# A change to a kernel

A Trainium2 kernel in raw Bass for eight cores. Each change is traced through the code before it is run; then its result is given, and at the end why.

## The inputs

From the reference program:

~~~python
kernel_name = 'mk_xattn_ffn_d1_seqx_r4_6da7fd'
~~~

The reference program's inputs, by name, type and shape, before any split over the cores:

~~~text
x: float32 [16, 256, 512]
ctx_2048: float32 [16, 256, 512]
mask_Bx1x2048_fk1: float32 [16, 1, 512]
L0_xattn_Wq: float32 [256, 256]
L0_xattn_bq: float32 [256]
L0_xattn_Wk: float32 [256, 256]
L0_xattn_bk: float32 [256]
L0_xattn_Wv: float32 [256, 256]
L0_xattn_bv: float32 [256]
L0_ffn_lut: float32 [16]
L0_ffn_gate_idx: int32 [1376, 512]
L0_ffn_up_idx: int32 [1376, 512]
L0_ffn_down_idx: int32 [512, 1376]
~~~

## The kernel

This version passes the check below. Parts that the changes do not touch are left out, as marked.

~~~python
import math
from contextlib import ExitStack
import concourse.bass as bass
from concourse import mybir
ALU = mybir.AluOpType
ACT = mybir.ActivationFunctionType
X = mybir.AxisListType.X
F32 = mybir.dt.float32
F16 = mybir.dt.float16
BF16 = mybir.dt.bfloat16
F32R = mybir.dt.float32r
I32 = mybir.dt.int32
U32 = mybir.dt.uint32
U16 = mybir.dt.uint16
F8 = mybir.dt.float8e4
P = 128
CORES = 8
BATCHES, C, T = 16, 256, 512
B = BATCHES // CORES
H, D = 16, 16
INTER, LUT = 1376, 16
# ... lines 22 to 25 left out
WCOLS = DOWN0 + IT * T
Q = 32
LQ = LUT // 4
GROUP = 512
GROUPS = -(-WCOLS // GROUP)
LOOKS = 2 * GROUPS
# ... lines 32 to 38 stand in the diff
SLOTS = 3
QPART = (0, 0, 1)
# ... lines 41 to 47 stand in the diff
KMASK = (0, 1, 0, 1)
MAXROW = 4 * 14 + EXTRA
HIGH = 0xFFFFF000
# ... lines 51 to 56 left out
STEPS = 16
PAIRS = 2
TURNS = PAIRS * STEPS
# ... lines 60 to 73 stand in the diff
    if b == 0 and m < len(FIRST_STEPS):
        made += [("step", b, n) for n in FIRST_STEPS[m]]
    elif m + LEAD < TURNS:
# ... lines 77 to 90 stand in the diff
BY_DVE = [e for e in RING if e[0] not in ("ks", "qs")]
def looks_at(b, m):
    return [n for n in range(LOOKS) if LOOK_TURN[n] == b * TURNS + m]
# ... lines 94 to 100 stand in the diff
    return spread_turn(k // 2) - 2 + k % 2
def wait(eng, sem, value):
    if value > 0:
        eng.wait_ge(sem, value)
def settle(eng, sem):
    eng.sem_inc(sem, 1)
# ... lines 107 to 113 stand in the diff
    with ExitStack() as keep:
        w = keep.enter_context(nc.sbuf_tensor("w", [P, 2, WCOLS], F16))
# ... lines 116 to 124 stand in the diff
    def sb_in(some, name, shape, dt=F32):
        return some.enter_context(nc.sbuf_tensor(name, shape, dt))
    def sem(name):
        return st.enter_context(nc.semaphore(name))
    qs = sb("qs", [P, 2, 4, T])
    ks = sb("ks", [P, 2, 4, T])
    vt = sb("vt", [P, 2, 2, 4, 8, DW])
    with ExitStack() as early:
        zero = sb_in(early, "zero", [P, 4, T])
# ... lines 134 to 148 stand in the diff
    diag = sb("diag", [P, 2, LQ, Q], F16)
    eye = sb("eye", [P, Q])
    weight = sb("weight", [P, 2])
    bits16 = sb("bits16", [P, 2], U16)
    lut_q = sb("lut_q", [P, 3, LQ])
    pick = sb("pick", [P, 4])
    picked = sb("picked", [P, LQ, 4])
# ... lines 156 to 161 stand in the diff
    mv = sb("mv", [P, 2, 2])
# ... lines 163 to 166 left out
    mt = sb("mt", [16, 2, 2, P])
# ... lines 168 to 195 left out
    with ExitStack() as some:
        ps_s = some.enter_context(nc.psum_tensor("ps_s", [P, 2 * RINGS, 512], F32))
        ps_j = some.enter_context(nc.psum_tensor("ps_j", [P, 512], F32))
        ps_t = some.enter_context(nc.psum_tensor("ps_t", [P, 2, 512], F32))
        ps_o = some.enter_context(nc.psum_tensor("ps_o", [P, 512], F32))
# ... lines 201 to 207 left out
    bias_in = sem("bias_in")
# ... lines 209 to 211 left out
    ring_out = sem("ring_out")
    ring_act = sem("ring_act")
    hold_done = sem("hold_done")
# ... lines 215 to 219 left out
    mask_in = sem("mask_in")
    mrow_out = sem("mrow_out")
    blank_out = sem("blank_out")
    blank_rdy = sem("blank_rdy")
    ones_set = sem("ones_set")
    sel_rdy = sem("sel_rdy")
    mparts_rdy = sem("mparts_rdy")
    ident_rdy = sem("ident_rdy")
# ... lines 228 to 233 stand in the diff
    mb_in = sem("mb_in")
    idx_in = [sem("idx_in%d" % r) for r in range(IDXS)]
# ... lines 236 to 239 left out
    xn_rdy = sem("xn_rdy")
# ... lines 241 to 246 stand in the diff
    mask_set = [sem("mask_set%d" % s) for s in range(4)]
    t_done = sem("t_done")
# ... lines 249 to 254 stand in the diff
    tm_in = sem("tm_in")
# ... lines 256 to 284 left out
    def down_columns(n, t):
        return [slice(0, T)] if (n, t) != (NG - 1, GTT - 1) else [slice(0, T // 2), slice(T // 2, T)]
    NSTACK = 16 * 2 * SLOTS
    def by_dma(b, s):
# ... lines 289 to 295 stand in the diff
        if e in HELD:
            eng.wait_ge(hold_done, HELD.index(e) + 1)
        else:
            eng.wait_ge(ring_done, PLACE[e] + 1)
    def drained(eng, e):
        if e in HELD:
            eng.wait_ge(hold_out, HELD.index(e) + 1)
        elif e in BY_ACT:
            eng.wait_ge(ring_act, BY_ACT.index(e) + 1)
        else:
            eng.wait_ge(ring_out, BY_DVE.index(e) + 1)
    def parts_of(name, b, half):
        if (name, b, half) in HELD:
# ... lines 309 to 320 left out
    def spread_mask(eng, b, s):
        for side, dst in ((0, qs), (1, ks)):
            rows = mask_rows[bass.ds(b, 1), side, :, :].rearrange("o s t -> (o s) t")
            eng.dma_start(dst[EXTRA:P:4, s // 2, 2 * (s % 2):2 * (s % 2) + 2, :],
                          rows.unsqueeze(1).to_broadcast([2 * D, 2, T])).then_inc(mask_set[s], 16)
    def make_words(eng, k):
        j, at = k // 2, k % 2 * GROUP
        n = group_width(k)
        eng.wait_ge(idx_in[k % IDXS], 16 * (k // IDXS + 1))
        if j >= 2 and k % 2 == 0:
            eng.wait_ge(spread_in[j % REPS], 64 * (j // REPS))
        eng.activation(words[:, j % 2, at:at + n], idx_sb[:, k % IDXS, 0:n], ACT.Exp, scale=LN2).then_inc(words_rdy, 1)
    def cut_low(eng, e, cuts):
        low = parts_of(*e)[:, 1, :]
# ... lines 335 to 340 stand in the diff
            def load_rows(b):
                sp.dma_start(xn[:], x[bass.ds(b, 1), :, :].rearrange("o (p t) f -> p (o t) f", p=P)
                             ).then_inc(rows_in, 16)
            def load_context(b, par):
                sp.dma_start(cm[:], ctx[bass.ds(b, 1), :, :].rearrange("o (p t) f -> p (o t) f", p=P)
                             ).then_inc(ctx_in, 16)
                sp.dma_start(mb[:, par, :], mask[bass.ds(b, 1), 0, :].to_broadcast([P, T])).then_inc(mb_in, 16)
            def stack(b, s, readers):
                half, g2 = s // 2, s % 2
                for which, name in enumerate("kq" if b == 0 else "qk"):
                    dst, parts = {"q": (qs, QPART), "k": (ks, KPART)}[name]
                    src = parts_of(name, b, half)
                    sp.wait_ge(parts_rdy, b * 4 + 2 * half + which + 1)
                    settle(sp, settled)
                    wait(sp, t_done, readers)
                    for slot in range(SLOTS):
                        sp.dma_start(dst[slot:P:4, half, 2 * g2:2 * g2 + 2, :],
                                     src[64 * g2:64 * g2 + 64, parts[slot], :]).then_inc(stack_in[s], 16)
            def gather(b, s):
# ... lines 360 to 365 stand in the diff
                for i in range(4):
# ... lines 367 to 411 stand in the diff
                    if turn == 18 and last:
# ... lines 413 to 420 stand in the diff
            batches(body)
            gather(B, 0)
            for n in range(NG):
                if n + 1 < NG:
                    load_group(n + 1)
                for t in range(GTT):
                    for c, cols in enumerate(down_columns(n, t)):
                        sp.wait_ge(f_res_rdy, n * GTT + (t + 1) + c)
                        settle(sp, settled)
                        sp.dma_start(out[n, t * P:(t + 1) * P, cols], res[:, t, cols]).then_inc(f_stored[t], 16)
            sp.wait_ge(f_stored[0], 16 * NG)
            sp.wait_ge(f_stored[1], 16 * (NG + 1))
# ... lines 433 to 441 stand in the diff
                               pattern=[[-1, P]], channel_multiplier=1).then_inc(ident_rdy, 1)
            pool.dma_start(mask_sq[:], mask.rearrange("b o (j p) -> (b o j) p", p=P)).then_inc(mask_sq_in, 16)
# ... lines 444 to 446 left out
            for base, slot in ((SEL2, 0), (SEL2, 1), (SEL1, 0)):
# ... lines 448 to 454 stand in the diff
            pool.memset(vt[:, :, :, :, :, D:DW], 1.0).then_inc(ones_rdy, 1)
# ... lines 456 to 458 left out
            def load_indices(k):
                wait(pool, words_rdy, k - IDXS + 1)
                pool.dma_start(idx_sb[:, k % IDXS, 0:group_width(k)], idx[:, k * GROUP:k * GROUP + group_width(k)]
                               ).then_inc(idx_in[k % IDXS], 16)
# ... lines 463 to 466 left out
            def mask_values(b, par, half):
                drained(pool, ("v", b, half))
                drained(pool, ("mask", 0, 0))
                pool.tensor_tensor(vt[:, par, half, :, :, 0:D], vt[:, par, half, :, :, 0:D],
                                   mcol[:, b, :].unsqueeze(2).unsqueeze(3).to_broadcast([P, 4, 8, D]), ALU.mult
                                   ).then_inc(v_rdy, 1)
            pool.wait_ge(half_rdy, 1)
# ... lines 474 to 488 stand in the diff
                settle(pool, settled)
                pool.dma_start(den_rows[half, :, :].rearrange("h (c t) -> (h c) t", t=64),
                               rden[:, half, :]).then_inc(bounce, 16)
                wait(pool, stored, u * 16)
# ... lines 493 to 518 left out
            def load_tm(b, par):
                m8 = mask[bass.ds(b, 1), 0, :].rearrange("o (c t) -> o c t", t=64)
                pool.dma_start(tm[:, par, :], m8.to_broadcast([8, 8, 64])).then_inc(tm_in, 16)
            def body(b, par, last=False):
# ... lines 523 to 530 stand in the diff
                        settle(pool, settled)
                        spread_mask(pool, b + 1 if turn > 0 else b, s % 4)
# ... lines 533 to 552 left out
        def _(act):
            def raise_part(e):
                rows = rows_of(*e)
                drained(act, e)
                act.activation(rows[:, 0, :], rows[:, 1, :], ACT.Copy, scale=NEAREST).then_inc(raised, 1)
            def take_out(n, p2, before):
# ... lines 559 to 562 left out
                wait(act, gathered[p2], before * GATHER)
                act.activation(o_sb[:, p2, :], ps_o[:], ACT.Copy).then_inc(o_rdy, 1)
            def load_weight(name, half):
                w_sb, of = {"q": (wq_sb, wq), "k": (wk_sb, wk)}[name]
                cols = slice(half * P, (half + 1) * P)
                act.dma_start(w_sb[:, :, cols], of[:, cols].rearrange("(p k) o -> p k o", p=P)
                              ).then_inc(weight_in[(name, half)], 16)
# ... lines 570 to 585 stand in the diff
            load_weight("k", 1)
            load_weight("q", 1)
            act.dma_start(wv_sb[:], wv.rearrange("(p k) o -> p k o", p=P)).then_inc(wv_in, 16)
            act.dma_start(bv_b[:], bv.to_broadcast([P, C])).then_inc(bv_in, 16)
            def body(b, par, last=False):
                for m in range(TURNS):
# ... lines 592 to 595 left out
                    act.wait_ge(t_done, b * TURNS + (m + 1))
                    if pp == 0:
# ... lines 598 to 603 stand in the diff
                        act.activation(w[:, part, k * GROUP:k * GROUP + group_width(k)], ps_j[:, 0:group_width(k)],
                                       ACT.Copy).then_inc(look_out, 1)
                    if not last and m - 1 in NEXT_JOBS and NEXT_JOBS[m - 1] in "qk":
                        which = "qk".index(NEXT_JOBS[m - 1])
                        raise_part(("qk"[which], b + 1, m // (TURNS // 2)))
# ... lines 609 to 633 stand in the diff
                    act.wait_ge(turned, n * GTT + (t + 1))
                    act.activation(xt[:, par, :, :, t * P:(t + 1) * P],
                                   ps_x[:, t % 2, :].rearrange("p (a k t) -> p a k t", a=2, k=KT),
                                   ACT.Copy).then_inc(xt_rdy, 1)
            take_out(4 * B - 1, 1, 2 * B - 1)
            def group(n, par, last=False):
                for i in range(IT):
# ... lines 641 to 643 left out
                    act.activation(sil[0:w, i % 2, :], ps_g[0:w, i % 2, 0:GT], ACT.Silu,
                                   scale=scales[0:w, 0:1]).then_inc(sil_rdy, 1)
# ... lines 646 to 650 left out
        def _(dve):
            links = [0]
            def link(ins):
                links[0] += 1
                ins.then_inc(dv, 1)
# ... lines 656 to 661 stand in the diff
                    ins = dve.bn_stats(stats[:, t, :], xn[:, t, :])
                link(ins)
                settle(dve, settled)
                for t in range(2):
                    ins = dve.bn_aggr(mv[:, t, :], stats[:, t, :])
                link(ins)
                dve.tensor_scalar(ve[:], mv[:, :, 1], EPS, None, ALU.add).then_inc(var_rdy, 1)
            def normalise(b):
                dve.wait_ge(rstd_rdy, b + 1)
                for t in range(2):
                    ins = dve.tensor_scalar(xn[:, t, :], xn[:, t, :], mv[:, t, 0:1], rstd[:, t:t + 1],
                                            ALU.subtract, ALU.mult)
                ins.then_inc(xn_rdy, 1)
            def full(e):
                filled(dve, e)
# ... lines 677 to 680 left out
            def take_rows(b, par, half, name):
                e = (name, b, half)
                bias = b_sb[:, half:half + 1] if name == "q" else b_sb[:, 2 + half:3 + half]
                if (b, half) == (1, 0):
                    drained(dve, (name + "s", 0, 1))
                if (b, half) == (1, 1):
                    for s in range(2):
                        dve.wait_ge(stack_in[s], NSTACK)
                full(e)
                dve.wait_ge(mb_in, 16 * (b + 1))
                dve.scalar_tensor_tensor(out=rows_of(*e)[:, 1, :], in0=place_of(e), scalar=bias, in1=mb[:, par, :],
                                         op0=ALU.add, op1=ALU.mult).then_inc(hold_out if e in HELD else ring_out, 1)
            def take_v(b, par, half):
                e = ("v", b, half)
                full(e)
                wait(dve, pv_done, (b - 1) * 16)
                dve.wait_ge(bv_in, 16)
                dve.tensor_tensor(vt[:, par, half, :, :, 0:D],
                                  place_of(e).rearrange("p (j h d) -> p j h d", j=4, d=D),
                                  bv_b[:, half * P:(half + 1) * P].rearrange("p (h d) -> p h d", d=D)
                                  .unsqueeze(1).to_broadcast([P, 4, 8, D]), ALU.add
                                  ).then_inc(hold_out if e in HELD else ring_out, 1)
# ... lines 703 to 709 stand in the diff
                                         op0=ALU.mult, op1=ALU.subtract).then_inc(ring_out, 1)
            def maxima(b, n):
                s, col = n // QTURNS, n % QTURNS
                full(("step", b, n))
                dve.tensor_reduce(mx[:, s % 2, col:16:8], place_of(("step", b, n)), X, ALU.max).then_inc(ring_out, 1)
            def hot(k, t):
# ... lines 716 to 720 left out
                at = k % 2 * GROUP // 2
# ... lines 722 to 744 left out
            def table_pick():
                dve.wait_ge(ident_rdy, 2)
# ... lines 747 to 752 stand in the diff
            def table_parts():
                link(dve.reciprocal(lt[:, 3:4], lt[:, 2:3]))
                link(dve.tensor_scalar(lt[:, 4:5], lt[:, 3:4], 2.0 ** 8, None, ALU.mult))
                link(dve.tensor_scalar(lut_q[:, 0, :], lut_q[:, 0, :], lt[:, 4:5], None, ALU.mult))
                link(dve.tensor_copy(lut16[:], lut_q[:, 0, :]))
                link(dve.tensor_copy(lut_q[:, 1, :], lut16[:]))
                link(dve.tensor_tensor(lut_q[:, 2, :], lut_q[:, 0, :], lut16[:], ALU.subtract))
            def table_unscale():
                link(dve.tensor_scalar(scales[:, 0:1], lt[:, 2:3], 2.0 ** -19, None, ALU.mult))
                link(dve.tensor_scalar(scales[:, 1:2], lt[:, 3:4], 2.0 ** -24, None, ALU.mult))
                link(dve.tensor_scalar(lt[:, 5:6], lt[:, 2:3], lt[:, 2:3], None, ALU.mult))
                link(dve.tensor_scalar(lt[:, 6:7], lt[:, 5:6], lt[:, 2:3], None, ALU.mult))
                link(dve.tensor_scalar(scales[:, 2:3], lt[:, 6:7], 2.0 ** -3, None, ALU.mult))
            def table_weights():
                for col, of in ((0, (64.0, 32.0, 8.0, 0.5)), (1, (2056.0, 4112.0, 8224.0, 16448.0))):
                    link(dve.tensor_scalar(weight[:, col:col + 1], pick[:, 0:1], of[0], None, ALU.mult))
                    for a in range(1, 4):
                        link(dve.scalar_tensor_tensor(out=weight[:, col:col + 1], in0=pick[:, a:a + 1], scalar=of[a],
                                                      in1=weight[:, col:col + 1], op0=ALU.mult, op1=ALU.add))
                for k in range(2):
# ... lines 773 to 824 stand in the diff
                    ins = dve.bn_stats(f_stats[:, t, :], xg[:, par, t, :])
# ... lines 826 to 849 left out
            def body(b, par, last=False):
                for m in range(TURNS):
                    for name, of, n in entries_of(b, m):
                        if name == "step":
                            maxima(of, n)
# ... lines 855 to 861 stand in the diff
                        which = "qk".index(NEXT_JOBS[m - 2])
                        cut_high(("qk"[which], b + 1, m // (TURNS // 2)), 4 * b + 4 + 2 * (m // (TURNS // 2)) + which)
                    for k in range(1, GROUPS):
# ... lines 865 to 873 stand in the diff
                    if m == 25:
# ... lines 875 to 883 left out
            def group(n, par, last=False):
# ... lines 885 to 901 left out
                for t in range(GTT):
                    wait(dve, f_stored[t % 2], n * 16)
                    for c, cols in enumerate(down_columns(n, t)):
                        dve.wait_ge(down_done, n * GTT + (t + 1) + c)
                        dve.scalar_tensor_tensor(out=res[:, t % 2, cols], in0=down_place(t, cols),
                                                 scalar=scales[:, 2:3], in1=xg[:, par, t, cols],
                                                 op0=ALU.mult, op1=ALU.add).then_inc(f_res_rdy, 1)
            for n in range(NG):
# ... lines 910 to 916 stand in the diff
                if name == "q":
                    pe.wait_ge(xn_rdy, b + 1)
# ... lines 919 to 931 stand in the diff
                k, part = n // 2, n % 2
                wide = group_width(k)
# ... lines 934 to 939 stand in the diff
                        ones = onehot[:, k % 2, e % 2, g, 0:wide // 2].bitcast(F8)
                        ins = pe.matmul(ps_j[Q * g:Q * g + Q, 0:wide], diag[:, part, e, :],
                                        ones[:, e // 2:2 * wide:2], start=e == 0, stop=e == LQ - 1)
                ins.then_inc(look_done, 1)
            def pair_scores(ps, left, right, half, pair, at):
                for hp in range(2):
                    rows = slice(64 * hp, 64 * hp + 64)
# ... lines 947 to 949 left out
            def stack_pairs(ps, name, s):
# ... lines 951 to 956 stand in the diff
                    for part, base in enumerate(SEL_AT[name]):
                        at = base + 2 * P * (s % 2) + pair
# ... lines 959 to 988 left out
            def values(b, par, g):
                s, j = g // 4, g % 4
                half, h0 = s // 2, 4 * (s % 2)
                pe.wait_ge(exp_done, b * TURNS + PAIRS * (g + 1))
                if j == 0:
                    wait(pe, o_rdy, b * 4 + s)
# ... lines 995 to 1001 stand in the diff
                                    probs[:, g % 2, i, :], start=(j == 0), stop=(j == 3))
# ... lines 1003 to 1018 stand in the diff
                    wait(pe, xt_rdy, n * GTT + (t - 1))
                    for part in range(2):
# ... lines 1021 to 1025 left out
            def body(b, par, last=False):
                for m in range(TURNS):
                    g, pp = m // PAIRS, m % PAIRS
# ... lines 1029 to 1035 stand in the diff
                                fill(e)
                        if g > 0:
# ... lines 1038 to 1044 stand in the diff
                    wait(pe, exp_done, b * TURNS + m)
                    pair_scores(ps_t, ks, qs, half, 2 * g2 + pp, j * P).then_inc(t_done, 1)
# ... lines 1047 to 1093 left out
def kernel(x, ctx_2048, mask_Bx1x2048_fk1, L0_xattn_Wq, L0_xattn_bq, L0_xattn_Wk, L0_xattn_bk, L0_xattn_Wv,
# ... lines 1095 to 1105 left out
    def by_row(v):
        v = a(v)
# ... lines 1108 to 1115 stand in the diff
    split = {"x": a(x), "ctx": a(ctx_2048), "mask": a(mask_Bx1x2048_fk1)}
    maps = [{**{n: c(v[B * core:B * core + B]) for n, v in split.items()}, **shared} for core in range(CORES)]
# ... lines 1118 to 1124 left out
~~~

## The check

Each version is built for the chip and then run in the instruction-level simulator with its race detector on. The run must end, and the outputs must be finite and agree with the reference within bounds. A version can fail by a data race, a semaphore race, a deadlock, NaN or inf, wrong values, a read of memory that it has not written, or a refusal by the build. The simulator fills memory that was never written with NaN and refuses most reads of bytes that still belong to an earlier tile. The race detector takes semaphore waits and drains, with what follows from them, as order. Queue order serves between TensorE's matmuls and transposes, except in the row-tile case below; on another engine it does not order a compute instruction's write after an earlier compute instruction's read, whatever the distance. It also counts as data races, when nothing orders them, two engines on one PSUM bank and 32-partition quadrant, reads included; two matmuls from different row tiles of one tiling mode into one bank and quadrant; and two Pool instructions in which different Q7 cores both read or both write the same 16 partitions, the cores being counted from each operand's start partition. A wait on an engine's compute instruction covers its earlier compute instructions. Most reads of SBUF or PSUM bytes last written under another tensor's name are refused, padding included.

## Change 1, to the kernel above

~~~diff
--- before.py
+++ after.py
@@ -32,7 +32,7 @@
 REPS = 2
 WIDE = 2 * GROUP
 IDXS = 3
-FIRST_GROUPS = 6
+FIRST_GROUPS = 4
 NEG = 1.0e6
 LN2 = math.log(2.0)
 EPS = 1e-5
@@ -41,7 +41,7 @@
 KPART = (1, 0, 0)
 SEL2, SEL1, MSEL = 8, 528, 1056
 SEL_AT = {"q": (SEL2, SEL1 - 4), "k": (SEL2 - 2, SEL1)}
-WARM = 32
+WARM, KEEP = 28, (0, 3, 5)
 EXTRA = 3
 MASKS = 4
 QMASK = (0, 0, 1, 1)
@@ -60,14 +60,17 @@
 QTURNS = TURNS // 4
 LEAD = 11
 RINGS = 2
-FIRST_STEPS = ((8,), (9,), (10, 11), (12, 13), (14, 15))
-NEXT_JOBS = {4: "v", 7: "q", 9: "k", 19: "v", 23: "q", 25: "k"}
-MAX_TURNS = (5, 13, 21, 29)
-LOOK_TURN = [1 + n * (B * TURNS - 3) // (LOOKS - 1) for n in range(LOOKS)]
+FIRST_STEPS = ((8,), (9,), (10,), (11, 12), (13, 14), (15,), (16,), (17,), (18, 19))
+EARLY = 6
+V_LATE = 4
+NEXT_JOBS = {9: "q", 11: "k", 13: "v", 19: "v", 23: "q", 25: "k"}
+MAX_TURNS = ((6, 13, 21, 29), (5, 13, 21))
+FIRST_LOOKS = (2, 4, 6, 7)
+LOOK_TURN = list(FIRST_LOOKS) + [8 + n * (B * TURNS - 10) // (LOOKS - len(FIRST_LOOKS) - 1) for n in range(LOOKS - len(FIRST_LOOKS))]
 def first_entries():
     steps = [("step", 0, n) for n in range(QTURNS)]
     stacks = [(name, 0, s) for s in range(2) for name in ("ks", "qs")]
-    return [("mask", 0, 0), ("k", 0, 0), ("q", 0, 0)] + stacks[0:2] + steps + [("max", 0, 0)] + stacks[2:4]
+    return [("k", 0, 0), ("q", 0, 0)] + stacks[0:2] + steps + [("max", 0, 0), ("mask", 0, 0)] + stacks[2:4]
 def entries_of(b, m):
     last = b == B - 1
     made = []
@@ -77,14 +80,16 @@
         made.append(("step", b, m + LEAD))
     elif not last:
         made.append(("step", b + 1, m + LEAD - TURNS))
-    if m in MAX_TURNS and not (last and m == MAX_TURNS[-1]):
-        s = MAX_TURNS.index(m) + 1
+    if m in MAX_TURNS[b]:
+        s = MAX_TURNS[b].index(m) + 1
         made.append(("max", b + s // 4, s % 4))
+    if b == 0 and m == V_LATE:
+        made.append(("v", 0, 1))
     if m in NEXT_JOBS and not last:
         made.append((NEXT_JOBS[m], b + 1, m // (TURNS // 2)))
     return made
 FIRST = first_entries()
-HELD = [("k", 0, 1), ("q", 0, 1), ("v", 0, 0), ("v", 0, 1)]
+HELD = [("k", 0, 1), ("q", 0, 1), ("v", 0, 0)]
 RING = FIRST + [e for b in range(B) for m in range(TURNS) for e in entries_of(b, m)]
 PLACE = {e: i for i, e in enumerate(RING)}
 BY_ACT = [e for e in RING if e[0] in ("ks", "qs")]
@@ -94,7 +99,7 @@
 def group_width(k):
     return min(GROUP, WCOLS - k * GROUP)
 def hot_turn(k, t):
-    return LOOK_TURN[2 * k - 3] + 1 + t if k > 1 else t
+    return (LOOK_TURN[2 * k - 3] + 1 + t) if k > 1 else 1 + 2 * k + k * t
 def spread_turn(j):
     return hot_turn(2 * j - 3, 1) + 1
 def words_turn(k):
@@ -107,7 +112,7 @@
 def batches(body):
     for b in range(B):
         body(b, b % 2, last=b == B - 1)
-def build(nc, x, ctx, mask, wq, bq, wk, bk, wv, bv, lut, idx, out):
+def build(nc, x, ctx, mask, wq, bqk, wk, wv, bv, lut, idx, out):
     xmid = nc.dram_tensor("xmid", [B, C, T], F32, kind="Internal").ap()
     mask_rows = nc.dram_tensor("mask_rows", [B, 2, 2 * D, T], F32, kind="Internal").ap()
     den_rows = nc.dram_tensor("den_rows", [2, H // 2, T], F32, kind="Internal").ap()
@@ -116,9 +121,9 @@
         scales = keep.enter_context(nc.sbuf_tensor("scales", [P, 4], F32))
         ident16 = keep.enter_context(nc.sbuf_tensor("ident16", [P, P], F16))
         with ExitStack() as st:
-            layer(nc, st, x, ctx, mask, wq, bq, wk, bk, wv, bv, lut, idx, xmid, mask_rows, den_rows,
+            layer(nc, st, x, ctx, mask, wq, bqk, wk, wv, bv, lut, idx, xmid, mask_rows, den_rows,
                   w, scales, ident16, out)
-def layer(nc, st, x, ctx, mask, wq, bq, wk, bk, wv, bv, lut, idx, xmid, mask_rows, den_rows,
+def layer(nc, st, x, ctx, mask, wq, bqk, wk, wv, bv, lut, idx, xmid, mask_rows, den_rows,
           w, scales, ident16, out):
     def sb(name, shape, dt=F32):
         return st.enter_context(nc.sbuf_tensor(name, shape, dt))
@@ -134,15 +139,18 @@
         picks = sb_in(early, "picks", [P, 4, T])
     probs = sb("probs", [P, 2, 4, T])
     mb = sb("mb", [P, 2, T])
+    mshift = sb("mshift", [P, 2])
     mcol = sb("mcol", [P, 2, 4])
     mask_sq = sb("mask_sq", [B * 4, P])
     o_sb = sb("o_sb", [P, 2, T])
+    with ExitStack() as early:
+        nz = sb_in(early, "nz", [P, 2, T])
     num = sb("num", [P, 2, T])
+    mz = nz[:, 1, :]
     rows2 = sb("rows2", [P, 2, T])
     rb, xr = rows2[:, 0, :], rows2[:, 1, :]
     sel = picks[:, 0:3, :].rearrange("p a t -> p (a t)")
     msel = sel[:, MSEL:MSEL + 2 * P].rearrange("p (o r) -> p o r", o=2)
-    mz = picks[:, 3, :]
     den = sb("den", [64, 2, 64])
     rden = sb("rden", [64, 2, 64])
     tm = sb("tm", [64, 2, 64])
@@ -156,6 +164,7 @@
     ident = sb("ident", [P, P])
     b_sb = sb("b_sb", [P, 4])
     lut_b = sb("lut_b", [P, 3, LUT])
+    lutw = sb("lutw", [P, 2, LQ])
     lut16 = sb("lut16", [P, LQ], F16)
     lt = sb("lt", [P, 8])
     stats = sb("stats", [P, 2, 6])
@@ -228,6 +237,7 @@
     half_rdy = sem("half_rdy")
     ones_rdy = sem("ones_rdy")
     diag_rdy = sem("diag_rdy")
+    diag_set = sem("diag_set")
     dv = sem("dv")
     rows_in = sem("rows_in")
     ctx_in = sem("ctx_in")
@@ -241,6 +251,7 @@
     raised = sem("raised")
     hi_rdy = sem("hi_rdy")
     hi_out = sem("hi_out")
+    mhigh_rdy = sem("mhigh_rdy")
     mlow_rdy = sem("mlow_rdy")
     parts_rdy = sem("parts_rdy")
     stack_in = [sem("stack_in%d" % s) for s in range(4)]
@@ -249,6 +260,7 @@
     exp_done = sem("exp_done")
     pv_done = sem("pv_done")
     max_in = sem("max_in")
+    max0_in = sem("max0_in")
     hot_rdy = sem("hot_rdy")
     o_rdy = sem("o_rdy")
     gathered = [sem("gathered0"), sem("gathered1")]
@@ -289,7 +301,7 @@
         return b + 1 if s >= 2 else b
     def place_of(e):
         if e in HELD:
-            return (ps_t[:, 0, :], ps_t[:, 1, :], ps_j[:], ps_o[:])[HELD.index(e)]
+            return (ps_t[:, 0, :], ps_t[:, 1, :], ps_j[:])[HELD.index(e)]
         at = 2 * (PLACE[e] % RINGS)
         return ps_s[:, at:at + 2, :] if e[0] in ("step", "ks", "qs") else ps_s[:, at, :]
     def filled(eng, e):
@@ -335,6 +347,12 @@
         eng.wait_ge(hi_rdy, cuts + 1)
         eng.tensor_tensor(low.bitcast(F32R) if e in FIRST else low, rows_of(*e)[:, 1, :], rows_of(*e)[:, 0, :],
                           ALU.subtract).then_inc(parts_rdy, 1)
+    def max_rows(eng, n):
+        half, g2 = n % 4 // 2, n % 2
+        drained(eng, ("max", n // 4, n % 4))
+        for part in range(2):
+            eng.dma_start(qs[MAXROW + 4 * part:P:64, half, 2 * g2:2 * g2 + 2, :],
+                          mt[:, g2, part, :]).then_inc(max_in if n else max0_in, 16)
     with nc.Block() as block:
         @block.sync
         def _(sp):
@@ -360,6 +378,8 @@
                 if 4 * b + s == 0:
                     return
                 half, g2 = ((s - 1) % 4) // 2, (s - 1) % 2
+                if 4 * b + s == 1:
+                    sp.wait_ge(mrow_out, 16 * (2 * MASKS + B))
                 sp.wait_ge(o_rdy, b * 4 + s)
                 settle(sp, settled)
                 wait(sp, res_rdy, b * 2 + (-2, -1, -1, 0)[s])
@@ -367,45 +387,28 @@
                     sp.dma_start(num[64 * g2 + 16 * i:64 * g2 + 16 * i + 16, half, :],
                                  o_sb[32 * i:32 * i + 16, g2, :]).then_inc(gathered[g2], 16)
                 sp.dma_start(den[32 * g2:32 * g2 + 32, half, :], o_sb[D:P:32, g2, :]).then_inc(gathered[g2], 16)
-            def max_rows(n, half, g2):
-                drained(sp, ("max", n // 4, n % 4))
-                for part in range(2):
-                    sp.dma_start(qs[MAXROW + 4 * part:P:64, half, 2 * g2:2 * g2 + 2, :],
-                                 mt[:, g2, part, :]).then_inc(max_in, 16)
             load_rows(0)
             load_context(0, 0)
-            sp.wait_ge(mparts_rdy, 1)
-            sp.wait_ge(blank_out, 16)
-            for b in range(B):
-                sp.dma_start(mask_rows[b, 1, :, :].rearrange("(h j) t -> h j t", j=D)[:, 14:16, :],
-                             mz[4:6, :].unsqueeze(1).to_broadcast([2, 2, T])).then_inc(mrow_out, 16)
-            for side in range(2):
-                for j in range(MASKS):
-                    at = 32 * (2 * side + (QMASK, KMASK)[side][j])
-                    sp.dma_start(mask_rows[:, side, j:2 * D:D, :],
-                                 mz[at:at + B, :].unsqueeze(1).to_broadcast([B, 2, T])).then_inc(mrow_out, 16)
             for j in range(REPS):
                 spread_words(sp, j)
-            max_rows(0, 0, 0)
             sp.wait_ge(hold_done, 2)
             load_rows(1)
+            max_rows(sp, 0)
             stack(0, 2, 0)
-            sp.wait_ge(hold_done, len(HELD))
-            load_context(1, 1)
             def load_group(n):
                 sp.wait_ge(stored, (n + 1) * 32)
                 settle(sp, settled)
                 sp.dma_start(xg[:, n % 2, :, :], group_rows(xmid, n)).then_inc(x_sem[n % 2], 16)
             def body(b, par, last=False):
                 for turn in range(TURNS):
-                    if turn == 2 * (1 - b):
+                    if turn == 0:
                         stack(b, 3, b * TURNS)
+                    if turn == V_LATE + 1 and not last:
+                        filled(sp, ("v", 0, 1))
+                        load_context(1, 1)
                     if turn in (2, 10, 18, 26):
                         gather(b, turn // QTURNS)
-                    if turn in (6, 14, 22):
-                        s = turn // QTURNS + 1
-                        max_rows(b * 4 + s, s // 2, s % 2)
-                    if turn == 12 and not last:
+                    if turn == 14 and not last:
                         stack(b + 1, 0, b * TURNS + QTURNS)
                     if turn == 17 and not last:
                         stack(b + 1, 1, b * TURNS + 2 * QTURNS)
@@ -413,8 +416,6 @@
                         load_group(0)
                     if turn == 28 and not last:
                         stack(b + 1, 2, b * TURNS + 3 * QTURNS)
-                    if turn == 30 and not last:
-                        max_rows(b * 4 + 4, 0, 0)
                     for j in range(REPS, -(-GROUPS // 2)):
                         if spread_turn(j) == b * TURNS + turn:
                             spread_words(sp, j)
@@ -433,9 +434,6 @@
         @block.gpsimd
         def _(pool):
             pool.memset(zero[:, 0, :], 0.0).then_inc(blank_rdy, 1)
-            pool.wait_ge(ones_set, 1)
-            for b in range(B):
-                pool.dma_start(num[b:P:32, 0, :], mask[b, :, :].to_broadcast([4, T])).then_inc(mask_in, 16)
             pool.memset(ident[:], 0.0).then_inc(ident_rdy, 1)
             pool.wait_ge(ident_rdy, 1)
             pool.affine_select(out=ident[:], in_=ident[:], compare_op=ALU.not_equal, fill=1.0, base=0,
@@ -448,7 +446,7 @@
                 pool.tensor_copy(sel[:, base:base + 4 * P].rearrange("p (x s c) -> p x s c", s=SLOTS + 1, c=2)[:, :, slot, :].bitcast(F32R),
                                  ident[:].rearrange("p (x c) -> p x c", c=2)).then_inc(sel_rdy, 1)
             slot3 = msel.rearrange("p o (h d s) -> p o h d s", h=2, s=SLOTS + 1)
-            for side, rows, row in ((0, slice(0, 2), 0), (0, slice(2, 4), 32), (1, slice(0, 4, 2), 64),
+            for side, rows, row in ((0, slice(0, 2), 0), (0, slice(2, 4), 64), (1, slice(0, 4, 2), 32),
                                     (1, slice(1, 4, 2), 96), (1, slice(14, 16), 2)):
                 pool.tensor_copy(slot3[:, side, :, rows, SLOTS].bitcast(F32R),
                                  ident[:, row:row + 1].unsqueeze(2).to_broadcast([P, 2, 2])).then_inc(sel_rdy, 1)
@@ -474,15 +472,29 @@
             inv_std(0)
             pool.wait_ge(ctx_in, 16)
             pool.dma_start(mask_rows.rearrange("b s j t -> (b s j) t"), zero[:, 0, :]).then_inc(blank_out, 16)
-            for k in range(5):
+            for k in range(IDXS):
+                load_indices(k)
+            pool.wait_ge(mparts_rdy, 1)
+            pool.wait_ge(mlow_rdy, 1)
+            pool.wait_ge(blank_out, 16)
+            for b in range(B):
+                pool.dma_start(mask_rows[b, 1, :, :].rearrange("(h j) t -> h j t", j=D)[:, 14:16, :],
+                               mz[4:6, :].unsqueeze(1).to_broadcast([2, 2, T])).then_inc(mrow_out, 16)
+            for side in range(2):
+                for j in range(MASKS):
+                    at = 32 * side + 64 * (QMASK, KMASK)[side][j]
+                    pool.dma_start(mask_rows[:, side, j:2 * D:D, :],
+                                   mz[at:at + B, :].unsqueeze(1).to_broadcast([B, 2, T])).then_inc(mrow_out, 16)
+            for k in range(IDXS, FIRST_GROUPS):
                 load_indices(k)
             pool.wait_ge(mrow_out, 16 * (2 * MASKS + B))
             for s in (2, 3):
                 spread_mask(pool, 0, s)
-            for k in range(5, FIRST_GROUPS + IDXS):
+            for k in range(FIRST_GROUPS, FIRST_GROUPS + IDXS):
                 load_indices(k)
             mask_values(0, 0, 0)
-            mask_values(0, 0, 1)
+            for cuts, e in enumerate(HELD[:2]):
+                cut_low(pool, e, 2 + cuts)
             def send_inverse(b, half):
                 u = b * 2 + half
                 pool.wait_ge(rden_rdy, u + 1)
@@ -523,8 +535,12 @@
                 for turn in range(TURNS):
                     if turn == 0:
                         load_tm(b, par)
-                    if turn == 5 and not last:
+                    if turn == 7 and not last:
                         inv_std(b + 1)
+                    if b == 0 and turn == V_LATE + 1:
+                        mask_values(0, 0, 1)
+                    if turn - 1 in MAX_TURNS[b]:
+                        max_rows(pool, b * 4 + MAX_TURNS[b].index(turn - 1) + 1)
                     if turn % QTURNS == 0 and (b > 0 if turn == 0 else not last):
                         s = turn // QTURNS - 1
                         pool.wait_ge(t_done, b * TURNS + turn)
@@ -570,16 +586,24 @@
             def copy_high(e, cuts):
                 act.wait_ge(hi_rdy, cuts + 1)
                 act.activation(parts_of(*e)[:, 0, :].bitcast(F32R), rows_of(*e)[:, 0, :], ACT.Copy).then_inc(hi_out, 1)
+            def make_diagonals():
+                act.wait_ge(diag_set, 1)
+                for part in range(2):
+                    for t in range(LQ):
+                        ins = act.activation(diag[:, part, t, :], eye[:], ACT.Copy, scale=lutw[:, part, t:t + 1])
+                ins.then_inc(diag_rdy, 1)
             def take_stack(e):
                 name, _, s = e
                 filled(act, e)
                 act.activation({"ks": ks, "qs": qs}[name][:, s // 2, 2 * (s % 2):2 * (s % 2) + 2, :].bitcast(F32R),
                                place_of(e), ACT.Copy).then_inc(ring_act, 1)
+            load_weight("k", 0)
+            act.wait_ge(ones_set, 1)
+            for b in range(B):
+                act.dma_start(num[b:P:32, 0, :], mask[b, :, :].to_broadcast([4, T])).then_inc(mask_in, 16)
+            load_weight("q", 0)
+            act.dma_start(b_sb[:], bqk).then_inc(bias_in, 16)
             act.dma_start(lut_b[:, 0, :], lut.to_broadcast([P, LUT])).then_inc(small_in, 16)
-            load_weight("q", 0)
-            load_weight("k", 0)
-            act.dma_start(b_sb[:, 0:2], bq).then_inc(bias_in, 16)
-            act.dma_start(b_sb[:, 2:4], bk).then_inc(bias_in, 16)
             act.wait_ge(half_rdy, 1)
             act.activation(lt[:, 7:8], mhalf[:, 0:1], ACT.Exp)
             act.wait_ge(rows_in, 16)
@@ -598,6 +622,8 @@
                         wait(act, pv_done, b * 16 + (g - 1))
                     act.activation(probs[:, g % 2, 2 * pp:2 * pp + 2, :], ps_t[:], ACT.Exp,
                                    scale=0.25).then_inc(exp_done, 1)
+                    if b == 0 and m == 0:
+                        take_stack(("qs", 0, 1))
                     for n in looks_at(b, m):
                         act.wait_ge(look_done, n + 1)
                         k, part = n // 2, n % 2
@@ -609,25 +635,23 @@
                     for k in range(FIRST_GROUPS, GROUPS):
                         if words_turn(k) == b * TURNS + m:
                             make_words(act, k)
-            act.wait_ge(mlow_rdy, 1)
-            act.activation(mz.bitcast(F32R), num[:, 1, :], ACT.Copy).then_inc(mparts_rdy, 1)
+            act.wait_ge(mhigh_rdy, 1)
+            act.activation(mz[0:64, :].bitcast(F32R), num[0:64, 1, :], ACT.Copy).then_inc(mparts_rdy, 1)
             raise_part(("k", 0, 0))
             copy_high(("k", 0, 0), 0)
             raise_part(("q", 0, 0))
             copy_high(("q", 0, 0), 1)
             take_stack(("ks", 0, 0))
-            make_words(act, 0)
+            for k in range(2):
+                make_words(act, k)
             take_stack(("qs", 0, 0))
-            for k in range(1, 4):
+            for k in range(2, 4):
                 make_words(act, k)
+            make_diagonals()
+            take_stack(("ks", 0, 1))
             for e in HELD[:2]:
                 raise_part(e)
-            for e in FIRST[-2:]:
-                take_stack(e)
-            for k in range(4, FIRST_GROUPS):
-                make_words(act, k)
             act.wait_ge(blank_out, 16)
-            act.wait_ge(mrow_out, 16 * (2 * MASKS + B))
             batches(body)
             def take_turned(n, par):
                 for t in range(GTT):
@@ -656,6 +680,9 @@
                 dve.wait_ge(dv, links[0])
             dve.memset(num[:, 0, :], 1.0).then_inc(ones_set, 1)
             dve.memset(mhalf[:], -0.5).then_inc(half_rdy, 1)
+            for col, keys in ((0, -1.0), (1, 4.0 * NEG)):
+                for row, value in ((0, float(col)), (32, keys), (64, float(col)), (96, keys)):
+                    dve.memset(mshift[row:row + 32, col:col + 1], value)
             def norm_stats(b):
                 dve.wait_ge(rows_in, (b + 1) * 16)
                 for t in range(2):
@@ -703,7 +730,9 @@
             def take_max(b, s):
                 rows = place_of(("max", b, s))[0:16, 0:P]
                 full(("max", b, s))
-                wait(dve, max_in, (b * 4 + s - 1) * 32)
+                if (b, s) == (0, 2):
+                    dve.wait_ge(max0_in, 32)
+                wait(dve, max_in, (b * 4 + s - 2) * 32)
                 link(dve.tensor_scalar(mt[:, s % 2, 0, :].bitcast(U32), rows.bitcast(U32), 0x80000000, HIGH,
                                        ALU.bitwise_xor, ALU.bitwise_and))
                 dve.scalar_tensor_tensor(out=mt[:, s % 2, 1, :], in0=rows, scalar=-1.0, in1=mt[:, s % 2, 0, :],
@@ -747,6 +776,7 @@
                 link(dve.tensor_copy(ident16[:], ident[:]))
                 link(dve.tensor_reduce(eye[:], ident[:].rearrange("p (q a) -> p q a", a=4), X, ALU.add))
                 link(dve.tensor_reduce(pick[:], ident[:].rearrange("p (q a) -> p a q", a=4), X, ALU.add))
+            def table_picked():
                 link(dve.tensor_tensor(picked[:], lut_b[:, 0, :].rearrange("p (t a) -> p t a", a=4),
                                        pick[:].unsqueeze(1).to_broadcast([P, LQ, 4]), ALU.mult))
                 link(dve.tensor_reduce(lut_q[:, 0, :], picked[:], X, ALU.add))
@@ -773,52 +803,45 @@
                     ins = dve.tensor_copy(bits16[:, k:k + 1], weight[:, 1:2])
                 link(ins)
             def table_diagonals():
-                for part in range(2):
-                    for t in range(LQ):
-                        ins = dve.tensor_scalar(diag[:, part, t, :], eye[:], lut_q[:, 1 + part, t:t + 1],
-                                                weight[:, 0:1], ALU.mult, ALU.mult)
-                ins.then_inc(diag_rdy, 1)
-            def mask_parts():
+                dve.tensor_scalar(lutw[:], lut_q[:, 1:3, :], weight[:, 0:1], None, ALU.mult).then_inc(diag_set, 1)
+            def mask_high():
                 rows = num[:, 0, :]
                 dve.wait_ge(mask_in, 16 * B)
-                link(dve.tensor_scalar(rows[64:P, :], rows[64:P, :], -1.0, 4.0 * NEG, ALU.add, ALU.mult))
-                cut = num[:, 1, :]
-                link(dve.tensor_scalar(cut.bitcast(U32), rows.bitcast(U32), HIGH, None, ALU.bitwise_and))
-                for low in (32, 96):
-                    ins = dve.tensor_tensor(cut[low:low + 32, :], rows[low:low + 32, :], cut[low:low + 32, :],
-                                            ALU.subtract)
-                ins.then_inc(mlow_rdy, 1)
+                link(dve.tensor_scalar(rows, rows, mshift[:, 0:1], mshift[:, 1:2], ALU.add, ALU.mult))
+                dve.tensor_scalar(num[:, 1, :].bitcast(U32), rows.bitcast(U32), HIGH, None, ALU.bitwise_and
+                                  ).then_inc(mhigh_rdy, 1)
+            def mask_low():
+                dve.wait_ge(mhigh_rdy, 1)
+                dve.tensor_tensor(mz[64:P, :].bitcast(F32R), num[64:P, 0, :], num[64:P, 1, :], ALU.subtract).then_inc(mlow_rdy, 1)
+            table_pick()
+            table_weights()
+            norm_stats(0)
+            mask_high()
+            normalise(0)
+            mask_low()
+            dve.wait_ge(bias_in, 16)
+            take_rows(0, 0, 0, "k")
             table_scale()
-            mask_parts()
-            table_pick()
-            norm_stats(0)
-            table_parts()
-            full(("mask", 0, 0))
-            dve.tensor_copy(mcol[:].rearrange("p b j -> p (b j)"), place_of(("mask", 0, 0))[:, 0:B * 4]
-                            ).then_inc(ring_out, 1)
-            normalise(0)
-            table_unscale()
-            table_weights()
-            dve.wait_ge(bias_in, 32)
-            take_rows(0, 0, 0, "k")
             cut_high(("k", 0, 0), 0)
             cut_low(dve, ("k", 0, 0), 0)
             take_rows(0, 0, 0, "q")
+            table_picked()
             cut_high(("q", 0, 0), 1)
             cut_low(dve, ("q", 0, 0), 1)
+            table_parts()
             table_diagonals()
             for n in range(QTURNS):
                 maxima(0, n)
             take_max(0, 0)
+            full(("mask", 0, 0))
+            dve.tensor_copy(mcol[:].rearrange("p b j -> p (b j)"), place_of(("mask", 0, 0))[:, 0:B * 4]
+                            ).then_inc(ring_out, 1)
             for e in HELD[:2]:
                 take_rows(0, 0, 1, e[0])
             take_v(0, 0, 0)
             for cuts, e in enumerate(HELD[:2]):
                 cut_high(e, 2 + cuts)
-                cut_low(dve, e, 2 + cuts)
-            for t in range(2):
-                hot(0, t)
-            take_v(0, 0, 1)
+            table_unscale()
             def f_norm(n, par):
                 dve.wait_ge(x_sem[par], (n // 2 + 1) * 16)
                 for t in range(GTT):
@@ -855,7 +878,7 @@
                         elif name == "max":
                             take_max(of, n)
                         elif name == "v":
-                            take_v(of, 1 - par, n)
+                            take_v(of, of % 2, n)
                         else:
                             take_rows(of, 1 - par, n, name)
                     if not last and m - 2 in NEXT_JOBS and NEXT_JOBS[m - 2] in "qk":
@@ -865,9 +888,9 @@
                         for t in range(2):
                             if hot_turn(k, t) == b * TURNS + m:
                                 hot(k, t)
-                    if m == 3 and not last:
+                    if m == 6 and not last:
                         norm_stats(b + 1)
-                    if m == 6 and not last:
+                    if m == 8 and not last:
                         normalise(b + 1)
                     if m == 9 and b > 0:
                         masked_inverse(b - 1, 1 - par, 1)
@@ -910,7 +933,7 @@
                 group(n, n % 2, last=n == NG - 1)
         @block.tensor
         def _(pe):
-            def project(name, b, half):
+            def project(name, b, half, pieces=(0, 1)):
                 ps = place_of((name, b, half))
                 cols = slice(half * P, (half + 1) * P)
                 pe.wait_ge(wv_in if name == "v" else weight_in[(name, half)], 16)
@@ -919,13 +942,13 @@
                 else:
                     pe.wait_ge(ctx_in, 16 * (b + 1))
                 if name == "v":
-                    for j in range(4):
+                    for j in [2 * piece + i for piece in pieces for i in range(2)]:
                         for t in range(2):
                             ins = pe.matmul(ps[:, j * P:(j + 1) * P], cm[:, t, j * P:(j + 1) * P],
                                             wv_sb[:, t, cols], start=t == 0, stop=t == 1)
                 else:
                     w_sb, src = (wq_sb, xn) if name == "q" else (wk_sb, cm)
-                    for t in range(2):
+                    for t in pieces:
                         ins = pe.matmul(ps, w_sb[:, t, cols], src[:, t, :], start=t == 0, stop=t == 1)
                 return ins
             def look_up(n):
@@ -934,6 +957,7 @@
                 wait(pe, look_out, n)
                 if n == 0:
                     drained(pe, ("v", 0, 0))
+                    pe.wait_ge(diag_rdy, 1)
                 pe.wait_ge(hot_rdy, k + 1)
                 for e in range(LQ):
                     for g in range(4):
@@ -951,6 +975,7 @@
                 parts = parts_of(name, 0, s // 2)
                 pe.wait_ge(sel_rdy, 1 + 3 + 5)
                 pe.wait_ge(mparts_rdy, 1)
+                pe.wait_ge(mlow_rdy, 1)
                 pe.wait_ge(parts_rdy, 1 + (name == "q"))
                 pe.wait_ge(hi_out, 1 + (name == "q"))
                 for pair in range(2):
@@ -995,7 +1020,6 @@
                 if g % 8 == 0:
                     pe.wait_ge(v_rdy, b * 2 + half + 1)
                 if b == 0 and g == 0:
-                    drained(pe, ("v", 0, 1))
                     pe.wait_ge(ones_rdy, 1)
                 for i in range(4):
                     ins = pe.matmul(ps_o[32 * i:32 * i + DW, :], vt[:, par, half, j, h0 + i, :],
@@ -1003,16 +1027,20 @@
                 ins.then_inc(pv_done, 1)
             pe.wait_ge(blank_rdy, 1)
             zeros = zero[:, 0, :].bitcast(BF16)
-            for _ in range(WARM):
-                pe.matmul(ps_j[:], zeros[:, 0:P], zeros[:, 0:T], start=True, stop=True)
-            for e in FIRST:
+            def keep_warm(times):
+                for _ in range(times):
+                    pe.matmul(ps_o[:], zeros[:, 0:P], zeros[:, 0:T], start=True, stop=True)
+            keep_warm(WARM)
+            for n, e in enumerate(FIRST):
                 fill(e)
-                if e[0] == "step" and e[2] in (1, 3, 5):
-                    held = HELD[e[2] // 2]
-                    project(*held).then_inc(hold_done, 1)
-            project(*HELD[3]).then_inc(hold_done, 1)
+                if n < len(KEEP):
+                    keep_warm(KEEP[n])
+                if e[0] == "step" and 1 <= e[2] <= 2 * len(HELD):
+                    held, piece = HELD[(e[2] - 1) // 2], (e[2] - 1) % 2
+                    ins = project(*held, pieces=(piece,))
+                    if piece == 1:
+                        ins.then_inc(hold_done, 1)
             pe.wait_ge(hold_out, 2)
-            pe.wait_ge(diag_rdy, 1)
             def turn_rows(n, par):
                 for t in range(GTT):
                     pe.wait_ge(xh_rdy, (n * GTT + (t + 1)) * 2)
@@ -1029,7 +1057,7 @@
                     s, j = g // 4, g % 4
                     half, g2 = s // 2, s % 2
                     made = entries_of(b, m)
-                    early = b == 0 and m < len(FIRST_STEPS)
+                    early = b == 0 and m < EARLY
                     if m % QTURNS == 0:
                         if not early:
                             for e in made:
@@ -1038,7 +1066,9 @@
                             values(b, par, g - 1)
                         elif b > 0:
                             values(b - 1, 1 - par, STEPS - 1)
-                        pe.wait_ge(max_in, (b * 4 + (s + 1)) * 32)
+                        if b * 4 + s == 0:
+                            pe.wait_ge(max0_in, 32)
+                        wait(pe, max_in, (b * 4 + s) * 32)
                     if m % QTURNS > 0 and not early:
                         for e in made:
                             fill(e)
@@ -1108,8 +1138,9 @@
         return v.reshape(4, 2, 2, D, -1).transpose(0, 2, 3, 1, 4).reshape(v.shape)
     idx = np.concatenate([tiles(L0_ffn_gate_idx), tiles(L0_ffn_up_idx), tiles(L0_ffn_down_idx)], axis=1)
     shared = {
-        "wq": c(by_row(L0_xattn_Wq).T), "bq": c(by_row(L0_xattn_bq).reshape(2, P).T),
-        "wk": c(by_row(L0_xattn_Wk).T), "bk": c(by_row(L0_xattn_bk).reshape(2, P).T),
+        "wq": c(by_row(L0_xattn_Wq).T),
+        "bqk": c(np.concatenate([by_row(v).reshape(2, P).T for v in (L0_xattn_bq, L0_xattn_bk)], axis=1)),
+        "wk": c(by_row(L0_xattn_Wk).T),
         "wv": c(a(L0_xattn_Wv).T), "bv": c(a(L0_xattn_bv).reshape(1, C)),
         "lut": c(a(L0_ffn_lut).reshape(1, LUT)), "idx": c(idx.reshape(4, Q, WCOLS).transpose(1, 0, 2).reshape(P, WCOLS)),
     }
~~~

### Trace

1. Hunks in order.
 - `FIRST_GROUPS` 6→4; `WARM`/`KEEP`; `FIRST_STEPS`, `EARLY`, `V_LATE`, `NEXT_JOBS`, `MAX_TURNS` per batch; `LOOK_TURN` starts 2, 4, 6, 7; `FIRST` puts `("mask",0,0)` after the max; `("v",0,1)` leaves `HELD` for the ring; `hot_turn` for k ≤ 1 changes.
 - `bq`, `bk` become `bqk`. New `mshift`, `lutw`, and `nz`, whose bytes `num` then takes; `mz = nz[:, 1, :]`. New semaphores `diag_set`, `mhigh_rdy`, `max0_in`.
 - SP: `max_rows` is shared, only n = 0 stays on SP; mask DMAs move to Pool; stack and context turns move; `gather` waits `mrow_out`.
 - Pool: mask quadrants reordered, mask row DMAs, two `cut_low`, late `mask_values`, `max_rows`.
 - ACT: `make_diagonals`, mask load, late `take_stack(("qs",0,1))`, `mrow_out` wait dropped.
 - DVE: prologue reordered, `hot(0, t)` calls and `take_v(0,0,1)` dropped from it, `of % 2` in `take_v`.
 - PE: `project` in pieces, `keep_warm` on `ps_o`, `diag_rdy` wait moved into `look_up(0)`, split max waits. Host: `bqk`.

2. Mask quadrants. Query high/low now sit at 0 and 64, key high/low at 32 and 96. `mshift` gives (0, 1) to rows 0 and 64, and (-1, 4·NEG) to 32 and 96. The DMA uses `at = 32 * side + 64 * (...)`: side 0 gives 0 or 64, side 1 gives 32 or 96. The `slot3` rows 64 and 32 were swapped to match. Row 4:6 holds (1+0)·1 = 1. The layout agrees.

3. Does the alias `nz`/`num` break the name rule? DVE writes `num[:,1,:]`; ACT reads `num[0:64,1,:]` and writes `mz[0:64]`; DVE reads `num[64:P,1,:]` and writes `mz[64:P]`. The halves are disjoint and each is read as `num` before it turns to `nz`. PE and Pool wait both `mparts_rdy` and `mlow_rdy`. The first gather takes `sp.wait_ge(mrow_out, 16 * (2 * MASKS + B))` = 160, against 2 + 8 = 10 DMAs of 16, so the DMA reads finish before `num` is overwritten. `mshift` memsets come before the linked instructions of `table_pick`, and those waits cover them.

4. Max rows. `max0_in` takes n = 0, `max_in` takes n = 1 to 6. `take_max(0,2)` waits `max0_in` 32; n = 3 waits `max_in` 32. Could a piece of `max_rows(2)` fill that 32? PE waits 32 at m = 8, fills max 2 at m = 13, and only then can Pool send `max_rows(2)`. The increments are separated. n = 4 waits 64, and PE at b = 1, m = 0 waits 128 = 4·32.

5. Ring order. Steps 8 to 19 are made by m = 8, and m = 9 gives 20. Max s = 1 at m = 6 follows step 15 (m = 5); s = 2 at 13 follows step 23 (m = 12); s = 3 at 21 follows 31 (m = 20); batch 1, s = 0 at 29 follows its step 7 (m = 28); batch 1, s = 1 at 5 follows step 15 (m = 4). DVE walks the same `entries_of`. The late `qs` copy on ACT follows exp 0, which needs only scores of the first stack; where PE makes early fills is left out.

6. Value and context. `("v",0,1)` enters at m = 4, SP waits `filled(sp, ("v", 0, 1))` before reloading `cm`, Pool scales it at turn 5, and `of % 2` gives par 0 for batch 0 and 1 for batch 1. The statistics run at m = 6, `inv_std` at turn 7, `normalise` at m = 8, q at m = 9: consistent.

7. Diagonals. DVE writes `lutw` after the last link of `table_parts` and raises `diag_set`; ACT scales `eye` by a [P,1] fp32 pointer, a legal operand. `look_up(0)` waits `diag_rdy`.

8. One-hot groups. Which line now makes group 0? Before, the DVE prologue held `for t in range(2): hot(0, t)`. The diff removes both lines and adds no call. The new `hot_turn(0, t)` = 1 + 0 + 0 = 1 looks meant for the body, where the call stands under `for k in range(1, GROUPS):`. Is that header altered? The hunk before it covers old lines 855 to 861; `which = ...` is 862, `cut_high(...)` 863, the loop header 864; the next hunk begins at 865 with `for t in range(2):`. New numbering agrees: 878 + 7 = 885, then three unchanged lines, then 888. So the header still starts at 1, and k = 0 is never visited.

9. Following it. `looks_at(0, 2)` gives n = 0, so at that turn PE is to run `look_up(0)` with `pe.wait_ge(hot_rdy, k + 1)`, that is 1. The increment inside `hot` is left out, but the wait of k + 1 fits one increment per group. The next producer is `hot(1, 0)` at `hot_turn` = 3 and `hot(1, 1)` at 4.
 DVE at m = 3 first takes the ring entries: `maxima(0, 11)` and `(0, 12)`, each with `full(...)`. PE fills those at its own turn 3, after the look-up of turn 2. PE waits for DVE to raise `hot_rdy`; DVE waits for PE to fill step 11. Neither can move.
 ACT also stands at `act.wait_ge(look_done, n + 1)` for n = 0.

10. Does any other order rescue it? If PE did get past by a later group's increment, the total would be one short, so the last group's wait `hot_rdy` ≥ GROUPS could never be met. The hang does not depend on the unseen place of the look-up within the turn.

11. Other places. `FIRST_GROUPS` = 4: Pool loads 0 to 2, then 3 (words 1), then 4 to 6 (words up to 4); ACT makes four in the prologue, so no cycle there. `parts_rdy` gets 1, 2 from DVE and 3, 4 from Pool, the latter behind `hi_rdy` 3 and 4, which cover DVE's earlier cuts. `bqk` columns 0:2 are q and 2:4 are k, as `take_rows` reads them. Pool's left-out turns for the next batch's value scaling cannot be judged.

12. Weighing: the lost `hot(0, t)` is certain on every schedule, and it stops PE in turn 2 of batch 0. No race or unwritten read was found that comes before it; the unwritten one-hot slot is never reached because the wait holds. The forecast is a deadlock of PE against DVE, with ACT behind them.

Verdict before the run: it deadlocks (chance of passing: 4 in 100).

### Result

The version deadlocked.

~~~text
DeadlockException: Deadlock detected!
simulate(): machine quiescent with 44 timeline(s) still parked — deadlock:
  core 0 I-1252: parked on SemWait { wait: SyncWait { sync_type: semaphore, id: 109, ant_name: Some("ring_done"), wait_mode: sem_ge_imm, wait_value: Some(20), wait_reg: None }, receive_overhead_ns: 7 }
  core 0 I-2010: parked on SemWait { wait: SyncWait { sync_type: semaphore, id: 162, ant_name: Some("hot_rdy"), wait_mode: sem_ge_imm, wait_value: Some(1), wait_reg: None }, receive_overhead_ns: 29 }
[cut]
~~~

## Trying a fix

Steps 8 and 9 found this. `hot_rdy` ≥ 1 is PE's wait in `look_up(0)`; `ring_done` ≥ 20 is DVE's wait for step 11, whose place in `RING` is 19. `range(1, GROUPS)` never reaches the new turn of `hot(0, t)`. The message is cut after these two waits.

~~~diff
--- before.py
+++ after.py
@@ -885,5 +885,5 @@
                         which = "qk".index(NEXT_JOBS[m - 2])
                         cut_high(("qk"[which], b + 1, m // (TURNS // 2)), 4 * b + 4 + 2 * (m // (TURNS // 2)) + which)
-                    for k in range(1, GROUPS):
+                    for k in range(GROUPS):
                         for t in range(2):
                             if hot_turn(k, t) == b * TURNS + m:
~~~

`hot_turn(0, t)` is 1 for both t, so DVE makes group 0 after step 9 and before step 11, in time for the look-up of turn 2. Groups 0 and 1 keep their order, and the total of `hot_rdy` is whole again. Its words come from the ACT prologue. The main risk is a race or a cycle in later turns that the early stop hid, in the moved stacks, maxima or left-out Pool lines; none was found in the printed lines. Chance of passing: 77 in 100.

The patched version passed the check.

The run confirms that group 0 was the missing work and that the later turns hold together under the check; the patched version was not run on a chip. The patch cures the fault: it supplies the producer in turn 1, adds no wait beyond those that `hot` itself holds (its body is left out) and gives up no part of the change. That the total of `hot_rdy` is whole again rests on the left-out body of `hot`. No run tested the other hunks alone.

## Why change 1 failed

The deciding rule comes from the code: a semaphore wait needs a producer that can run. Before the change the DVE prologue issued `hot(0, t)` outright, so the body loop could rightly start at 1. Dropping those calls left the new turn of group 0 without a loop index that reaches it. On a chip the same waits would hang too, and without group 0 the look-up would have no one-hot data (not run).

The trace in hindsight. The forecast was right, by the right cause. Step 8 decided it by proving from the hunk numbers that the loop still starts at 1; step 9 named the cycle.

Step 4 is false in "`max_in` takes n = 1 to 6": `MAX_TURNS` makes n = 1 to 4 in batch 0 and 5 to 7 in batch 1, so n = 1 to 7.

Steps 9 and 10 took one `hot_rdy` increment per group from a left-out body, and step 9 the place of the look-up from left-out lines. The message confirms that the wait for 1 parks. Step 5 left early fills open. The patched version settles the doubts on the other rearrangements for this check.

To carry over. When a change moves an unrolled first call from a prologue into a scheduled loop, check that the loop's range includes that index and that the producer can reach its turn without needing anything that the consumer does only after its wait.
